# A change to a kernel

A Trainium2 kernel in raw Bass. Each change is traced through the code before it is run; then its result is given, and at the end why.

## The inputs

From the reference program:

~~~python
kernel_name = 'mk_seq_postln_d1_jaxref_r8_ce12b5'
_drawn_inputs = setup_inputs
def setup_inputs(seed: int=0):
    np.random.seed(seed)
    _w = jnp.asarray
    def _L0_attn_setup():
        import jax, jax.numpy as jnp
        import numpy as np
        LN_EPS = 1e-05
        DENOM_EPS = 1e-06
        NUM_HEADS = 16
        def _layer_norm(x, gamma, beta):
            mu = jnp.mean(x, axis=-1, keepdims=True)
            var = jnp.mean(jnp.square(x - mu), axis=-1, keepdims=True)
            return (x - mu) * jax.lax.rsqrt(var + LN_EPS) * gamma + beta
        key = jax.random.key(seed)
        k1, k2, k3 = jax.random.split(key, 3)
        B, L, D = (4, 512, 128)
        x = jax.random.normal(k1, (B, L, D), dtype=jnp.float32)
        gamma = jnp.ones((D,), dtype=jnp.float32)
        beta = jnp.zeros((D,), dtype=jnp.float32)
        Wqkv = jax.random.normal(k2, (D, 3 * D), dtype=jnp.float32) / np.sqrt(D)
        Wout = jax.random.normal(k3, (D, D), dtype=jnp.float32) / np.sqrt(D)
        return {'x': x, 'gamma': gamma, 'beta': beta, 'Wqkv': Wqkv, 'Wout': Wout}
    _L0_attn_in = _L0_attn_setup()
    def _L0_ffn_setup():
        import jax, jax.numpy as jnp
        import numpy as np
        B, S, D, E, F = (2, 256, 128, 14, 256)
        key = jax.random.key(seed)
        k = jax.random.split(key, 4)
        h = jax.random.normal(k[0], (B, S, D), dtype=jnp.float32)
        router_w = jax.random.normal(k[1], (D, E), dtype=jnp.float32) * 0.02
        w1 = jax.random.uniform(k[2], (E, D, F), dtype=jnp.float32, minval=-1.0, maxval=1.0) * float(np.sqrt(6.0 / D))
        w2 = jax.random.uniform(k[3], (E, F, D), dtype=jnp.float32, minval=-1.0, maxval=1.0) * float(np.sqrt(6.0 / F))
        b1 = jnp.zeros((E, F), dtype=jnp.float32)
        b2 = jnp.zeros((E, D), dtype=jnp.float32)
        return {'h': h, 'router_w': router_w, 'w1': w1, 'b1': b1, 'w2': w2, 'b2': b2}
    _L0_ffn_in = _L0_ffn_setup()
    _d = {'L0_attn_x': _L0_attn_in['x'], 'L0_attn_gamma': _L0_attn_in['gamma'], 'L0_attn_beta': _L0_attn_in['beta'], 'L0_attn_Wqkv': _L0_attn_in['Wqkv'], 'L0_attn_Wout': _L0_attn_in['Wout'], 'L0_ffn_router_w': _L0_ffn_in['router_w'], 'L0_ffn_w1': _L0_ffn_in['w1'], 'L0_ffn_b1': _L0_ffn_in['b1'], 'L0_ffn_w2': _L0_ffn_in['w2'], 'L0_ffn_b2': _L0_ffn_in['b2']}
    _x0 = _d['L0_attn_x']
    _d['L0_attn_x'] = jax.random.normal(jax.random.fold_in(jax.random.key(seed), 1), (2, 1024, 128), dtype=_x0.dtype)
    del _x0
    return _d
def setup_inputs(seed=0):
    import zlib
    import numpy as np
    out = dict(_drawn_inputs(seed))
    spreads = {'L0_attn_gamma': (1.0, 0.6),
     'L0_attn_beta': (0.0, 0.1),
     'L0_ffn_b1': (0.0, 0.784),
     'L0_ffn_b2': (0.0, 0.769)}
    factors = {}
    for name, (base, spread) in spreads.items():
        noise = np.random.default_rng([zlib.crc32(name.encode()), seed]).standard_normal(out[name].shape)
        drawn = base * np.exp(spread * noise) if base else spread * noise
        out[name] = jnp.asarray(drawn.astype(out[name].dtype))
    for name, factor in factors.items():
        out[name] = (out[name] * factor).astype(out[name].dtype)
    return out
~~~

## The kernel

This version passes the check below. Parts that the changes do not touch are left out, as marked.

~~~python
from contextlib import ExitStack
import concourse.bass as bass
from concourse import mybir
F32 = mybir.dt.float32
BF16 = mybir.dt.bfloat16
F16 = mybir.dt.float16
I32 = mybir.dt.int32
ALU = mybir.AluOpType
ACT = mybir.ActivationFunctionType
AX = mybir.AxisListType.X
P = 128
D = 128
H, HD = 16, 8
E, F = 14, 256
B, S = 2, 1024
NT = B * S // P
C = 4
NC = NT // C
CB = NC // B
JB = S // P
FC = F // P
# ... lines 22 to 25 left out
U = 4
NP = NT + E - 1
TE = NT + 1
DL = D + E
# ... lines 30 to 43 left out
def build(nc, x, gamma, beta, wqkv, wout, router_w, w1, b1, w2, b2, out):
    with ExitStack() as ctx:
        def sb(name, shape, dt=F32):
            return ctx.enter_context(nc.sbuf_tensor(name, shape, dt))
        def ps(name, shape):
            return ctx.enter_context(nc.psum_tensor(name, shape, F32))
        def sem(name):
            return ctx.enter_context(nc.semaphore(name))
        x1_rows = nc.dram_tensor("x1_rows", [B * S, ROW], F32, kind="Internal").ap()
        out_rows = out.rearrange("b s d -> (b s) d")
        ident = sb("ident", [P, P])
        before = sb("before", [P, P], BF16)
        ones = sb("ones", [P, P], BF16)
        head_mask = sb("head_mask", [P, H])
# ... lines 58 to 64 left out
        col_i = sb("col_i", [P, P], I32)
        col_no = sb("col_no", [P, P], BF16)
        token_i = sb("token_i", [P, NT], I32)
# ... lines 68 to 79 stand in the diff
        vec_cols = sb("vec_cols", [P, E * FC + 2])
        w1_sb = sb("w1_sb", [P, E, WB])
        w2_sb = sb("w2_sb", [P, E, FC, D])
# ... lines 83 to 86 left out
        x_sb = sb("x_sb", [P, NT, D])
        stats = sb("stats", [P, NT, 6])
        mv = sb("mv", [P, NT, 2])
        var2 = sb("var2", [P, NT])
# ... lines 91 to 104 stand in the diff
        q_t = sb("q_t", [P, NT, P])
# ... lines 106 to 113 stand in the diff
        qs_t = sb("qs_t", [P, NT, P])
        from_x = sb("from_x", [P, NT, E])
        lg = sb("lg", [P, NT, E])
# ... lines 117 to 154 left out
        ps_t = ps("ps_t", [P, C, P])
        ps_r = ps("ps_r", [P, C * P])
        ps_q = ps("ps_q", [P, C * P])
        ps_k = ps("ps_k", [P, C, 2 * P])
        ps_a = ps("ps_a", [P, 512])
        ps_o = ps("ps_o", [P, C, 2 * P])
        ps_vec = ps_a[:, 0:E * FC + 2]
# ... lines 162 to 177 stand in the diff
        ps_xt = [ps_t[:, 0, :], ps_r[:, 0:P]]
        ps_h = [ps_q[:, 0:FC * P].rearrange("p (c n) -> p c n", c=FC),
                ps_k[:, 2, 0:FC * P].rearrange("p (c n) -> p c n", c=FC)]
        ps_y = [ps_o[:, 0, 0:D], ps_o[:, 2, 0:D]]
        x_in = [sem(f"x_in{c}") for c in range(NC)]
        vec_in, wqkv_in, wout_in, rw_in = sem("vec_in"), sem("wqkv_in"), sem("wout_in"), sem("rw_in")
        w1_in, w2_in, b2_in, b2k_in = sem("w1_in"), sem("w2_in"), sem("b2_in"), sem("b2k_in")
        pool_c = sem("pool_c")
        filler_ok = sem("filler_ok")
        rc_ps, rc_ok = sem("rc_ps"), sem("rc_ok")
        wot_ps, wot_ok, wor_ps, wor_ok = sem("wot_ps"), sem("wot_ok"), sem("wor_ps"), sem("wor_ok")
        vec_ps, vec_ok, b1_ok = sem("vec_ps"), sem("vec_ok"), sem("b1_ok")
        consts_ok = sem("consts_ok")
        b2_s, b2_split, b2k_zero = sem("b2_s"), sem("b2_split"), sem("b2k_zero")
        eps_zero, eps_ok = sem("eps_zero"), sem("eps_ok")
        dve_s = sem("dve_s")
# ... lines 194 to 206 stand in the diff
        x1_ok = sem("x1_ok")
        chosen_ok, lower_ok = sem("chosen_ok"), sem("lower_ok")
        below_ok, eexp_ok = sem("below_ok"), sem("eexp_ok")
# ... lines 210 to 217 left out
        h_ps, hid_ok, y_ps, y_free = sem("h_ps"), sem("hid_ok"), sem("y_ps"), sem("y_free")
        y_ok, st3_ok, mv3_ok = sem("y_ok"), sem("st3_ok"), sem("mv3_ok")
        w1_cur_in = [sem(f"w1_cur_in{k}") for k in range(U)]
# ... lines 221 to 228 stand in the diff
                                                            skip_runtime_bounds_check_because=KNOWN)[1]
        def tile_of(j, e):
            return nc.s_assert_within(j - e[j], max(0, j - (E - 1)), min(j, NT - 1),
                                      skip_runtime_bounds_check_because=KNOWN)
        @block.sync
        def _(sp):
            def load_x(c):
                b, h = c // CB, c % CB
                src = x[b].rearrange("(p j) d -> p j d", j=JB)[:, C * h:C * h + C, :]
                sp.dma_start(x_sb[:, C * c:C * c + C, :], src).then_inc(x_in[c], 16)
            load_x(0)
            load_x(1)
# ... lines 241 to 246 stand in the diff
            sp.wait_ge(b2k_zero, 1)
            for i in range(3):
                sp.dma_start(b2_k[i:i + 1, :], b2_part[:, i, :]).then_inc(b2k_in, 16)
            def store_x1(c):
                b, h = c // CB, c % CB
                sp.wait_ge(x1_ok, C * c + C)
                sp.wait_ge(weight_ok, c // CB + 1)
                dst = x1_rows.rearrange("(b p j) d -> b p j d", b=B, j=JB)[b][:, C * h:C * h + C, :]
                sp.dma_start(dst, rows[:, C * c:C * c + C, :]).then_inc(x1_out, 16)
            def load_w1(j):
                if j >= U:
                    sp.wait_ge(hid_ok, 2 * (j - U) + 2)
# ... lines 259 to 262 left out
            sp.wait_ge(w1_in, 16)
            sp.wait_ge(b1_ok, 1)
            sp.wait_ge(steps_ok, 1)
# ... lines 266 to 270 left out
        def _(pool):
# ... lines 272 to 274 left out
            pool.wait_ge(pool_c, P_IDENT0)
            pool.affine_select(out=ident[:], in_=ident[:], compare_op=ALU.not_equal, fill=1.0, base=0,
                               pattern=[[-1, P]], channel_multiplier=1).then_inc(pool_c, 1)
            pool.wait_ge(pool_c, P_IDENT)
            pool.tensor_scalar(cen_r[:, 0:D], ident[:], -1.0 / D, None, ALU.add).then_inc(pool_c, 1)
            pool.memset(exponent[:], -0.5).then_inc(pool_c, 1)
            pool.memset(head_mask[:], 1.0).then_inc(pool_c, 1)
            pool.wait_ge(pool_c, P_HM0)
            pool.affine_select(out=head_mask[:], in_=head_mask[:], compare_op=ALU.is_ge, fill=0.0, base=0,
                               pattern=[[-HD, H]], channel_multiplier=1).then_inc(pool_c, 1)
            pool.wait_ge(pool_c, P_HM1)
            pool.affine_select(out=head_mask[:], in_=head_mask[:], compare_op=ALU.is_ge, fill=0.0, base=HD - 1,
                               pattern=[[HD, H]], channel_multiplier=-1).then_inc(pool_c, 1)
            pool.wait_ge(pool_c, P_HEAD)
            pool.tensor_copy(blocks[:], head_mask[:].unsqueeze(2).to_broadcast([P, H, HD])).then_inc(pool_c, 1)
            def power(out_, in_, done):
                pool.tensor_tensor(out_, in_, exponent[:, 0:in_.shape[1]], ALU.pow).then_inc(done, 1)
            def rstd_1(c):
                pool.wait_ge(ve_ok, c + 1)
# ... lines 294 to 304 stand in the diff
                pool.tensor_scalar(neg2m[:], mv[:, :, 0], -2.0, None, ALU.mult).then_inc(neg2m_ok, 1)
                pool.tensor_scalar(neg2m_s[:], mv[:, :, 0], -2.0 * ROOT_D, None, ALU.mult).then_inc(neg2m_ok, 1)
            def split_b2():
# ... lines 308 to 310 left out
                pool.tensor_tensor(b2_rest[:, 0, :], b2_rows[:], b2_part[:, 0, :], ALU.subtract).then_inc(b2_s, 1)
# ... lines 312 to 314 left out
                pool.tensor_tensor(b2_rest[:, 1, :], b2_rest[:, 0, :], b2_part[:, 1, :], ALU.subtract).then_inc(b2_s, 1)
# ... lines 316 to 318 left out
            def first_biases():
                pool.wait_ge(w1_in, 16)
                pool.wait_ge(vec_ok, 1)
                pool.tensor_copy(w1_sb[:, :, F:WB],
                                 vec_cols[:, 0:E * FC].rearrange("p (e c) -> p e c", c=FC)).then_inc(b1_ok, 1)
            def rstd_2(c):
                o = slice(C * c, C * c + C)
                pool.wait_ge(var2_ok, C * c + C)
                pool.tensor_scalar(ve2[:, o], var2[:, o], LN_EPS, None, ALU.add).then_inc(ve2_ok, 1)
                pool.wait_ge(ve2_ok, c + 1)
# ... lines 329 to 344 stand in the diff
                               pattern=[[1, P]], channel_multiplier=-1).then_inc(pool_c, 1)
            pool.iota(prio_i[:], pattern=[[-1, E]], base=E, channel_multiplier=0).then_inc(pool_c, 1)
            pool.iota(step_i[:], pattern=[[-1, E]], base=0, channel_multiplier=1).then_inc(pool_c, 1)
            pool.iota(slot_i[:], pattern=[[P, NT]], base=0, channel_multiplier=1).then_inc(pool_c, 1)
            pool.iota(col_i[:], pattern=[[1, P]], base=0, channel_multiplier=0).then_inc(pool_c, 1)
            for b in range(B):
                t = pool.iota(token_i[:, b * JB:(b + 1) * JB], pattern=[[1, JB]], base=b * S, channel_multiplier=JB)
            t.then_inc(pool_c, 1)
            split_b2()
            first_biases()
            for c in range(NC):
                rstd_2(c)
            last_token = pool.to_reg(B * S - 1)
            pool.wait_ge(x1_out, 16 * NC)
# ... lines 359 to 366 left out
            for j in range(NP + BEHIND):
# ... lines 368 to 371 left out
                for t in applied_at(j):
                    stored += 1
                    pool.wait_ge(y_ok, stored)
                    pool.indirect_dma_start(out_rows, bass.IndirectOffsetOnAxis(ap=source[:, t:t + 1], axis=0),
                                            res[:, t, :], None, bounds_check=last_token,
# ... lines 377 to 387 stand in the diff
                act.copy(vec_cols[:], ps_vec).then_inc(vec_ok, 1)
                act.wait_ge(vec_ok, 1)
# ... lines 390 to 414 stand in the diff
            def widen(c):
                o = slice(c * C * P, (c + 1) * C * P)
                act.wait_ge(rden_ok, c + 1)
                act.copy(q_exp[:, o].rearrange("p (a e) -> p a e", e=HD),
                         rden[:, C * c:C * c + C, :].rearrange("p i h -> p (i h)").unsqueeze(2)
                         .to_broadcast([P, C * H, HD])).then_inc(wide_ok, 1)
            def squares(c):
                act.wait_ge(pre_ok, c + 1)
                act.wait_ge(neg2m_ok, 2)
                for t in range(C * c, C * c + C):
                    act.activation(rows[:, t, 0:D], pre[:, t, :], ACT.Square, bias=neg2m_s[:, t:t + 1], scale=ROOT_D,
                                   accum_out=var2[:, t:t + 1]).then_inc(var2_ok, 1)
            def eexp(p):
                o = slice(PT * p, PT * p + PT)
                act.wait_ge(below_ok, p + 1)
                act.activation(e_exp[:, o, :], scaled[:, o, :], ACT.Exp).then_inc(eexp_ok, 1)
            def x1(c):
                act.wait_ge(shift2_ok, c + 1)
                for t in range(C * c, C * c + C):
                    act.activation(rows[:, t, 0:D], pre[:, t, :], ACT.Identity, bias=shift2[:, t:t + 1],
# ... lines 435 to 473 stand in the diff
            x1(3)
            def tile_t(t):
                act.wait_ge(px_ps, t + 1)
                act.copy(xs_t[:, t, :], ps_xt[t % 2]).then_inc(px_ok, 1)
            def gelu(j, k):
                act.wait_ge(h_ps, j + 1)
                for c in range(FC):
                    act.activation(hid[:, k, c, :], ps_h[j % 2][:, c, :], ACT.Gelu,
                                   bias=w1_cur[:, k, F + c:F + c + 1]).then_inc(hid_ok, 1)
            def apply(t):
                act.wait_ge(shift3_ok, group_of(t) + 1)
                act.activation(res[:, t, :], acc[:, t, 0:D], ACT.Identity, bias=shift3[:, t:t + 1],
                               scale=rstd3[:, t:t + 1]).then_inc(y_ok, 1)
# ... lines 487 to 498 left out
        def _(dve):
            links = [0]
            def link(ins):
                links[0] += 1
                ins.then_inc(dve_s, 1)
                dve.wait_ge(dve_s, links[0])
# ... lines 505 to 510 left out
            def constants():
                dve.wait_ge(pool_c, P_TOKENS)
                dve.tensor_copy(prio[:], prio_i[:]).then_inc(consts_ok, 1)
                dve.tensor_copy(slot_no[:], slot_i[:]).then_inc(consts_ok, 1)
                dve.tensor_copy(col_no[:], col_i[:]).then_inc(consts_ok, 1)
                dve.tensor_copy(token_no[:], token_i[:]).then_inc(consts_ok, 1)
                dve.tensor_scalar(far[:], step_i[:], float(NT - 1), float(4 * NT), ALU.is_ge,
                                  ALU.mult).then_inc(consts_ok, 1)
                dve.memset(after_b[:, :, E:E + 1], 0.0).then_inc(consts_ok, 1)
# ... lines 520 to 525 stand in the diff
                for row, part in EPS_PARTS:
                    dve.memset(eps_k[row:row + 1, :], part).then_inc(eps_ok, 1)
            def stats1(c):
                dve.wait_ge(x_in[c], 16)
                ts = range(C * c, C * c + C)
                for t in ts:
                    last = dve.bn_stats(stats[:, t, :], x_sb[:, t, :])
                link(last)
                for t in ts:
                    last = dve.bn_aggr(mv[:, t, :], stats[:, t, :])
                last.then_inc(mv_ok, 1)
                dve.wait_ge(mv_ok, c + 1)
                dve.tensor_scalar(ve[:, C * c:C * c + C], mv[:, C * c:C * c + C, 1], LN_EPS, None,
                                  ALU.add).then_inc(ve_ok, 1)
# ... lines 540 to 545 stand in the diff
            def elu_q(c):
                o = slice(c * C * P, (c + 1) * C * P)
                dve.wait_ge(q_act, 2 * c + 2)
                dve.scalar_tensor_tensor(out=q_t[:, C * c:C * c + C, :].rearrange("p i n -> p (i n)"), in0=q_exp[:, o],
                                         scalar=1.0, in1=q_pos[:, o], op0=ALU.min, op1=ALU.add).then_inc(q_ok, 1)
            def elu_k(c):
                o = slice(C * c, C * c + C)
                dve.wait_ge(k_act, 2 * c + 2)
                dve.scalar_tensor_tensor(out=k_sb[:, o, :], in0=k_exp[:, o, :], scalar=1.0, in1=k_pos[:, o, :],
# ... lines 555 to 575 stand in the diff
                dve.tensor_tensor(qs_t[:, o, :].rearrange("p i n -> p (i n)"), q_t[:, o, :].rearrange("p i n -> p (i n)"),
                                  r_of(c), ALU.mult).then_inc(qs_ok, 1)
            def attended(c):
                o = slice(C * c, C * c + C)
                dve.wait_ge(wo_ps, c + 1)
                dve.tensor_tensor(lg[:, o, :], ps_o[:, :, D:DL], from_x[:, o, :], ALU.add).then_inc(lg_ok, 1)
                dve.scalar_tensor_tensor(out=pre[:, o, :], in0=x_sb[:, o, :], scalar=2.0, in1=ps_o[:, :, 0:D],
                                         op0=ALU.mult, op1=ALU.add).then_inc(pre_ok, 1)
            def route(p):
                o = slice(PT * p, PT * p + PT)
                prio_b = prio[:].unsqueeze(1).to_broadcast([P, PT, E])
                top_b = top[:, o].unsqueeze(2).to_broadcast([P, PT, E])
                dve.wait_ge(lg_ok, CB * p + CB)
# ... lines 589 to 606 left out
            def place():
# ... lines 608 to 616 left out
                dve.tensor_tensor(ids[:], in_tile[:], token_no[:].unsqueeze(2).to_broadcast([P, NT, NT]),
                                  ALU.mult).then_inc(ids_ok, 1)
# ... lines 619 to 621 left out
            def steps():
                link(dve.tensor_copy(begin_i[:], ps_rank[:, NT, :]))
                link(dve.tensor_scalar(btile_i[:], begin_i[:], 7, None, ALU.logical_shift_right))
                link(dve.tensor_tensor(begun[:, 1:E], btile_i[:, 1:E], step_e[:, 1:E], ALU.is_le))
                dve.tensor_reduce(count[:], begun[:, 1:E], AX, ALU.add).then_inc(count_ok, 1)
# ... lines 627 to 629 left out
            def owned():
                link(dve.tensor_tensor(after_b[:, :, 0:E], begin_i[:].unsqueeze(1).to_broadcast([P, NT, E]),
                                       slot_no[:].unsqueeze(2).to_broadcast([P, NT, E]), ALU.is_le))
                link(dve.tensor_tensor(owner[:], after_b[:, :, 0:E], after_b[:, :, 1:E + 1], ALU.subtract))
# ... lines 634 to 670 stand in the diff
            attended(2)
            attended(3)
# ... lines 673 to 685 left out
            def weighted(t):
                dve.wait_ge(acc_in[t], 16)
                dve.tensor_scalar(share[:, t, :], owner[:, t, :], acc[:, t, D:D + 1], None,
                                  ALU.mult).then_inc(share_ok, 1)
            def add(j):
# ... lines 691 to 703 left out
            for j in range(NP + BEHIND):
# ... lines 705 to 718 left out
                for start, end in GROUPS:
                    if t == end - 1:
                        dve.wait_ge(mv3_ok, end)
                        dve.tensor_scalar(ve3[:, start:end], mv3[:, start:end, 1], LN_EPS, None,
                                          ALU.add).then_inc(ve3_ok, 1)
        @block.tensor
        def _(pe):
# ... lines 726 to 740 stand in the diff
                pe.wait_ge(rw_in, 16)
                mm(ps_rc, cen_r[:, 0:D], rw_sb[:]).then_inc(rc_ps, 1)
            def weights_turn():
# ... lines 744 to 809 stand in the diff
                for i in range(C):
                    last = pe.transpose(r_of(c)[:, i * P:i * P + P], q_exp[:, (C * c + i) * P:(C * c + i + 1) * P], ident[:])
                last.then_inc(rt_ps, 1)
            def attend(c):
                pe.wait_ge(qs_ok, c + 1)
                pe.wait_ge(m_ok, c // CB + 1)
                if c:
# ... lines 817 to 823 stand in the diff
            def ranks(p):
                pe.wait_ge(lower_ok, p + 1)
                pe.wait_ge(chosen_ok, p + 1)
# ... lines 827 to 833 stand in the diff
                        mm(ps_rank[:, t + 1:NT, :], ones[:], chosen[:, t:t + 1, :].to_broadcast([P, NT - 1 - t, E]),
                           False, False)
                mm(ps_rank[:, PT * p:PT * p + PT, :], before[:], chosen[:, PT * p:PT * p + PT, :],
                   False, p == NPAIR - 1).then_inc(rk_ps, 1)
            def invert():
                pe.wait_ge(ids_ok, 1)
                pe.wait_ge(m_ok, B)
                for t in range(NT):
                    pe.wait_ge(spot_ok, t + 1)
                    last = mm(ps_src, at_spot[:, t, :], ids[:, t, :], t == 0, t == NT - 1)
                last.then_inc(src_ps, 1)
            def keep_busy(bank, n):
                for i in range(n):
                    mm(bank, ones[:], nothing[:])
            idle_k = ps_k[:, 2, 0:240]
            idle_q = ps_q[:, 0:240]
            pe.wait_ge(filler_ok, 2)
            keep_busy(idle_k, 16)
# ... lines 852 to 896 stand in the diff
            keep_busy(idle_q, 10)
            ranks(1)
            keep_busy(idle_q, 14)
            invert()
            keep_busy(idle_q, 4)
            pe.wait_ge(count_ok, 1)
            pe.wait_ge(qs_ok, NC)
            mm(ps_row, count[:], ident[:, 0:32]).then_inc(row_ps, 1)
            def turn(t):
# ... lines 906 to 908 left out
                pe.transpose(ps_xt[t % 2], acc[:, t, 0:D], ident[:]).then_inc(px_ps, 1)
            def hidden(j):
# ... lines 911 to 913 left out
                for c in range(FC):
                    last = mm(ps_h[j % 2][:, c, :], w1_cur[:, j % U, c * P:(c + 1) * P], tile)
# ... lines 916 to 954 left out
~~~

## The check

Each version is built for the chip and then run in the instruction-level simulator with its race detector on. The run must end, and the outputs must be finite and agree with the reference within bounds. A version can fail by a data race, a semaphore race, a deadlock, NaN or inf, wrong values, a read of memory that it has not written, or a refusal by the build. The simulator fills memory that was never written with NaN and refuses most reads of bytes that still belong to an earlier tile. The race detector takes semaphore waits and drains, with what follows from them, as order. Queue order serves between TensorE's matmuls and transposes, except in the row-tile case below; on another engine it does not order a compute instruction's write after an earlier compute instruction's read, whatever the distance. It also counts as data races, when nothing orders them, two engines on one PSUM bank and 32-partition quadrant, reads included; two matmuls from different row tiles of one tiling mode into one bank and quadrant; and two Pool instructions in which different Q7 cores both read or both write the same 16 partitions, the cores being counted from each operand's start partition. A wait on an engine's compute instruction covers its earlier compute instructions. Most reads of SBUF or PSUM bytes last written under another tensor's name are refused, padding included.

## Change 1, to the kernel above

~~~diff
--- before.py
+++ after.py
@@ -68,12 +68,19 @@
         token_no = sb("token_no", [P, NT])
         wqkv_sb = sb("wqkv_sb", [P, 3 * D])
         cen_r = sb("cen_r", [P, DL])
+        wk_r = sb("wk_r", [P, DL])
+        wqv_g = sb("wqv_g", [P, 2, D])
+        bq = sb("bq", [P, 1])
+        bv = sb("bv", [1, D])
+        bk_high = sb("bk_high", [P, D], BF16)
+        bk_mid = sb("bk_mid", [P, D], BF16)
+        bk_rest = sb("bk_rest", [P, 2, D])
+        bk_k = sb("bk_k", [P, 2, DL], BF16)
         wo_r = sb("wo_r", [P, DL])
         wo_sb = sb("wo_sb", [P, D])
         wo_t = sb("wo_t", [P, D])
         rw_sb = sb("rw_sb", [P, E])
-        eps_k = sb("eps_k", [P, C * H], BF16)
-        one_col = sb("one_col", [P, 1])
+        eps_k = sb("eps_k", [P, C * P], BF16)
         blocks = sb("blocks", [P, H, HD])
         nothing = sb("nothing", [P, 240], BF16)
         vec_rows = sb("vec_rows", [E * FC + 2, P])
@@ -91,14 +98,14 @@
         ve2 = sb("ve2", [P, NT])
         ve = sb("ve", [P, NT])
         rstd = sb("rstd", [P, NT])
+        shift = sb("shift", [P, NT])
         neg2m = sb("neg2m", [P, NT])
         neg2m_s = sb("neg2m_s", [P, NT])
         rstd2 = sb("rstd2", [P, NT])
         shift2 = sb("shift2", [P, NT])
         exponent = sb("exponent", [P, C])
         std = sb("std", [P, NT])
-        xn = sb("xn", [P, NT, D])
-        xh_t = sb("xh_t", [P, NT, P])
+        xn = sb("xn", [P, NT, D + 1])
         xn_t = sb("xn_t", [P, NT, P])
         q_exp = sb("q_exp", [P, NT * P])
         q_pos = sb("q_pos", [P, NT * P])
@@ -106,8 +113,10 @@
         k_parts = sb("k_parts", [P, 2 * NT, D])
         k_exp, k_pos = k_parts[:, 0:NT, :], k_parts[:, NT:2 * NT, :]
         k_sb = sb("k_sb", [P, NT, D])
-        v_sb = sb("v_sb", [P, NT, D])
-        ks_h = sb("ks_h", [P, B, H])
+        a_sb = sb("a_sb", [P, B, D + 1])
+        at_sb = sb("at_sb", [P, B, D])
+        ks_row = sb("ks_row", [1, B, D])
+        ks_w = sb("ks_w", [P, B, D])
         kv_t = sb("kv_t", [P, B, D])
         m_sb = sb("m_sb", [P, B, DL])
         rden = sb("rden", [P, NT, H])
@@ -162,16 +171,15 @@
         ps_rc = ps_o[:, 0, 0:E]
         ps_wot = ps_o[:, 2, 0:D]
         ps_wor = ps_o[:, 0, 0:DL]
+        ps_bkv = ps_r[:, 0:2 * D]
+        ps_bq = ps_r[:, 2 * D:2 * D + 1]
+        ps_sum = ps_a[:, 0:D + 1]
+        ps_at = ps_a[:, 132:132 + D]
+        ps_ksr = ps_a[0:1, 260:260 + D]
         ps_kvt = ps_a[:, 0:D]
-        ps_ks = ps_a[:, D:D + 1]
         ps_m = ps_a[:, 132:132 + DL]
-        def t_of(c):
-            return ps_r[:].rearrange("p (i n) -> p i n", n=P) if c % 2 else ps_t[:]
         def r_of(c):
             return ps_t[:].rearrange("p i n -> p (i n)") if c % 2 else ps_r[:]
-        def res_of(c):
-            bank = ps_o[:, 0, :] if c % 2 else ps_o[:, 2, :]
-            return bank[:, 0:C * E].rearrange("p (i e) -> p i e", e=E)
         ps_rank = ps_k[:, 0:2, :].rearrange("p i n -> p (i n)")[:, 0:TE * E].rearrange("p (t e) -> p t e", e=E)
         ps_src = ps_a[:, 0:NT]
         ps_row = ps_t[0:1, 1, 0:32]
@@ -194,13 +202,15 @@
         ve_ok, rstd_ok = sem("ve_ok"), sem("rstd_ok")
         var2_ok, ve2_ok, rstd2_ok, shift2_ok = sem("var2_ok"), sem("ve2_ok"), sem("rstd2_ok"), sem("shift2_ok")
         ve3_ok, rstd3_ok, shift3_ok = sem("ve3_ok"), sem("rstd3_ok"), sem("shift3_ok")
-        mv_ok, std_ok, neg2m_ok = sem("mv_ok"), sem("std_ok"), sem("neg2m_ok")
+        mv_ok, std_ok, neg2m_ok, shift_ok, x_ones = sem("mv_ok"), sem("std_ok"), sem("neg2m_ok"), sem("shift_ok"), sem("x_ones")
         xn0_ok, xn_ok = sem("xn0_ok"), sem("xn_ok")
-        xt_ps, xt_ok, xh_ok = sem("xt_ps"), sem("xt_ok"), sem("xh_ok")
-        q_ps, k_ps, res_ps = sem("q_ps"), sem("k_ps"), sem("res_ps")
-        q_act, k_act, v_ok, from_x_ok = sem("q_act"), sem("k_act"), sem("v_ok"), sem("from_x_ok")
+        xt_ps, xt_ok = sem("xt_ps"), sem("xt_ok")
+        q_ps, k_ps = sem("q_ps"), sem("k_ps")
+        q_act, k_act, from_x_ok = sem("q_act"), sem("k_act"), sem("from_x_ok")
+        wg_ok, bias_ps, bias_ok, bk_zero, bk_ok = sem("wg_ok"), sem("bias_ps"), sem("bias_ok"), sem("bk_zero"), sem("bk_ok")
         q_ok, k_ok = sem("q_ok"), sem("k_ok")
-        sum_ps, ks_ok, kvt_ok = sem("sum_ps"), sem("ks_ok"), sem("kvt_ok")
+        sum_ps, sum_ok, ks_ok = sem("sum_ps"), sem("sum_ok"), sem("ks_ok")
+        at_ps, at_ok, kvt_ps, kvt_ok = sem("at_ps"), sem("at_ok"), sem("kvt_ps"), sem("kvt_ok")
         m_ps, m_ok = sem("m_ps"), sem("m_ok")
         den_ps, rden_ok, wide_ok, rt_ps, qs_ok = sem("den_ps"), sem("rden_ok"), sem("wide_ok"), sem("rt_ps"), sem("qs_ok")
         wo_ps, pre_ok, lg_ok = sem("wo_ps"), sem("pre_ok"), sem("lg_ok")
@@ -221,8 +231,8 @@
         out_in = sem("out_in")
         block = ctx.enter_context(nc.Block())
         N_CONSTS = 7
-        (P_IDENT0, P_IDENT, P_CEN, P_EXPONENT, P_HM0, P_HM1, P_HEAD, P_BLOCKS, P_ONE_COL, P_BEF0, P_BEFORE,
-         P_PRIO, P_STEP, P_SLOT, P_COL, P_TOKENS) = range(1, 17)
+        (P_IDENT0, P_IDENT, P_CEN, P_EXPONENT, P_HM0, P_HM1, P_HEAD, P_BLOCKS, P_BEF0, P_BEFORE,
+         P_PRIO, P_STEP, P_SLOT, P_COL, P_TOKENS) = range(1, 16)
         def experts(engine):
             return nc.values_load_multi_w_load_instructions(step_row[0:1, 0:NP], engines=[engine.engine],
                                                             min_val=0, max_val=E - 1,
@@ -241,6 +251,10 @@
             load_x(2)
             load_x(3)
             sp.dma_start(wo_sb[:], wout).then_inc(wout_in, 16)
+            for c in range(NC):
+                sp.wait_ge(x_in[c], 16)
+            sp.wait_ge(wqkv_in, 16)
+            sp.wait_ge(rw_in, 16)
             sp.dma_start(w1_sb[:, :, 0:F], w1.rearrange("e d f -> d e f")).then_inc(w1_in, 16)
             sp.dma_start(w2_sb[:], w2.rearrange("e (c f) d -> f e c d", f=P)).then_inc(w2_in, 16)
             sp.wait_ge(b2_split, 1)
@@ -294,11 +308,10 @@
                 power(rstd[:, C * c:C * c + C], ve[:, C * c:C * c + C], rstd_ok)
             def norm1(c):
                 pool.wait_ge(x_in[c], 16)
-                pool.wait_ge(mv_ok, c + 1)
-                pool.wait_ge(rstd_ok, c + 1)
+                pool.wait_ge(shift_ok, 1)
                 for t in range(C * c, C * c + C):
-                    pool.tensor_scalar(xn[:, t, :], x_sb[:, t, :], mv[:, t, 0:1], rstd[:, t:t + 1],
-                                       ALU.subtract, ALU.mult).then_inc(xn_ok, 1)
+                    pool.tensor_scalar(xn[:, t, 0:D], x_sb[:, t, :], rstd[:, t:t + 1], shift[:, t:t + 1],
+                                       ALU.mult, ALU.add).then_inc(xn_ok, 1)
             def spreads():
                 pool.wait_ge(rstd_ok, NC)
                 pool.tensor_tensor(std[:], ve[:], rstd[:], ALU.mult).then_inc(std_ok, 1)
@@ -329,16 +342,14 @@
                 power(rstd2[:, o], ve2[:, o], rstd2_ok)
                 pool.wait_ge(rstd2_ok, c + 1)
                 pool.tensor_tensor(shift2[:, o], neg2m[:, o], rstd2[:, o], ALU.mult).then_inc(shift2_ok, 1)
+            pool.memset(xn[:, :, D:D + 1], 1.0).then_inc(x_ones, 1)
             pool.wait_ge(pool_c, P_EXPONENT)
             rstd_1(0)
             rstd_1(1)
-            norm1(1)
             rstd_1(2)
-            norm1(2)
             rstd_1(3)
+            spreads()
             norm1(3)
-            spreads()
-            pool.memset(one_col[:], 1.0).then_inc(pool_c, 1)
             pool.memset(before[:], 1.0).then_inc(pool_c, 1)
             pool.wait_ge(pool_c, P_BEF0)
             pool.affine_select(out=before[:], in_=before[:], compare_op=ALU.is_gt, fill=0.0, base=0,
@@ -377,11 +388,11 @@
                                             oob_is_err=False).then_inc(out_in, 16)
         @block.scalar
         def _(act):
+            act.dma_start(wqkv_sb[:], wqkv).then_inc(wqkv_in, 16)
+            act.dma_start(rw_sb[:], router_w).then_inc(rw_in, 16)
             act.dma_start(vec_rows[E * FC:E * FC + 1, :], gamma.rearrange("(a d) -> a d", a=1)).then_inc(vec_in, 16)
             act.dma_start(vec_rows[E * FC + 1:E * FC + 2, :], beta.rearrange("(a d) -> a d", a=1)).then_inc(vec_in, 16)
             act.dma_start(vec_rows[0:E * FC, :], b1.rearrange("e (c f) -> (e c) f", c=FC)).then_inc(vec_in, 16)
-            act.dma_start(wqkv_sb[:], wqkv).then_inc(wqkv_in, 16)
-            act.dma_start(rw_sb[:], router_w).then_inc(rw_in, 16)
             act.dma_start(b2_rows[:], b2).then_inc(b2_in, 16)
             def vectors():
                 act.wait_ge(vec_ps, 1)
@@ -390,25 +401,38 @@
             def router_weights():
                 act.wait_ge(wot_ps, 1)
                 act.copy(wo_t[:], ps_wot).then_inc(wot_ok, 1)
+            def scale_weights():
+                act.wait_ge(wqkv_in, 16)
+                gamma_col = vec_cols[:, E * FC:E * FC + 1]
+                act.mul(wk_r[:, 0:D], wqkv_sb[:, D:2 * D], gamma_col).then_inc(wg_ok, 1)
+                act.mul(wqv_g[:, 0, :], wqkv_sb[:, 0:D], gamma_col).then_inc(wg_ok, 1)
+                act.mul(wqv_g[:, 1, :], wqkv_sb[:, 2 * D:3 * D], gamma_col).then_inc(wg_ok, 1)
+            def biases():
+                act.wait_ge(bk_ok, 3)
+                act.copy(bq[:], ps_bq).then_inc(bias_ok, 1)
+                act.copy(bv[:], ps_bkv[0:1, D:2 * D]).then_inc(bias_ok, 1)
             def xt(c):
                 act.wait_ge(xt_ps, c + 1)
-                act.activation(xn_t[:, C * c:C * c + C, :], t_of(c), ACT.Identity,
-                               bias=vec_cols[:, E * FC + 1:E * FC + 2],
-                               scale=vec_cols[:, E * FC:E * FC + 1]).then_inc(xt_ok, 1)
-            def xh(c):
-                act.copy(xh_t[:, C * c:C * c + C, :], t_of(c)).then_inc(xh_ok, 1)
+                act.copy(xn_t[:, C * c:C * c + C, :], ps_t[:]).then_inc(xt_ok, 1)
             def q(c):
                 o = slice(c * C * P, (c + 1) * C * P)
                 act.wait_ge(q_ps, c + 1)
-                act.activation(q_exp[:, o], ps_q[:], ACT.Exp).then_inc(q_act, 1)
-                act.activation(q_pos[:, o], ps_q[:], ACT.Relu).then_inc(q_act, 1)
+                if c == 0:
+                    act.wait_ge(bias_ok, 2)
+                act.activation(q_exp[:, o], ps_q[:], ACT.Exp, bias=bq[:]).then_inc(q_act, 1)
+                act.activation(q_pos[:, o], ps_q[:], ACT.Relu, bias=bq[:]).then_inc(q_act, 1)
             def k(c):
                 o = slice(C * c, C * c + C)
                 act.wait_ge(k_ps, c + 1)
                 act.activation(k_exp[:, o, :], ps_k[:, :, 0:D], ACT.Exp).then_inc(k_act, 1)
                 act.activation(k_pos[:, o, :], ps_k[:, :, 0:D], ACT.Relu).then_inc(k_act, 1)
-            def v(c):
-                act.copy(v_sb[:, C * c:C * c + C, :], ps_k[:, :, D:2 * D]).then_inc(v_ok, 1)
+            def sums(b):
+                act.wait_ge(sum_ps, b + 1)
+                act.copy(a_sb[:, b, :], ps_sum).then_inc(sum_ok, 1)
+            def sums_t(b):
+                act.wait_ge(at_ps, b + 1)
+                act.copy(at_sb[:, b, :], ps_at).then_inc(at_ok, 1)
+                act.copy(ks_row[:, b, :], ps_ksr).then_inc(at_ok, 1)
             def heads_out(b):
                 act.wait_ge(m_ps, b + 1)
                 act.copy(m_sb[:, b, :], ps_m).then_inc(m_ok, 1)
@@ -435,39 +459,37 @@
                                    scale=rstd2[:, t:t + 1]).then_inc(x1_ok, 1)
             act.preload_act_table(ACT.Exp)
             vectors()
+            scale_weights()
+            biases()
             xt(0)
             router_weights()
             xt(1)
             k(0)
-            v(0)
-            xh(0)
-            k(1)
-            v(1)
-            xh(1)
             q(0)
             xt(2)
-            xh(2)
+            k(1)
             q(1)
             xt(3)
-            xh(3)
+            k(2)
+            sums(0)
+            sums_t(0)
             heads_out(0)
+            k(3)
             widen(0)
+            q(2)
             widen(1)
-            k(2)
-            v(2)
-            q(2)
-            k(3)
-            v(3)
+            sums(1)
+            sums_t(1)
             q(3)
             heads_out(1)
             widen(2)
             widen(3)
             squares(0)
             squares(1)
-            x1(0)
             squares(2)
             squares(3)
             eexp(0)
+            x1(0)
             x1(1)
             eexp(1)
             x1(2)
@@ -520,6 +542,28 @@
                 dve.wait_ge(consts_ok, N_CONSTS - 1)
                 dve.tensor_tensor(step_e[:], far[:], step_i[:], ALU.add).then_inc(consts_ok, 1)
                 dve.wait_ge(consts_ok, N_CONSTS)
+            def apply1(c):
+                dve.wait_ge(rstd_ok, c + 1)
+                for t in range(C * c, C * c + C):
+                    dve.tensor_scalar(xn[:, t, 0:D], x_sb[:, t, :], mv[:, t, 0:1], rstd[:, t:t + 1],
+                                      ALU.subtract, ALU.mult).then_inc(xn0_ok, 1)
+            def shift1(c):
+                o = slice(C * c, C * c + C)
+                dve.wait_ge(rstd_ok, c + 1)
+                dve.scalar_tensor_tensor(out=shift[:, o], in0=mv[:, o, 0], scalar=-1.0, in1=rstd[:, o],
+                                         op0=ALU.mult, op1=ALU.mult).then_inc(shift_ok, 1)
+            def key_bias():
+                dve.memset(bk_k[:], 0.0).then_inc(bk_zero, 1)
+                dve.wait_ge(bias_ps, 2)
+                bk = ps_bkv[:, 0:D]
+                link(dve.tensor_copy(bk_high[:], bk))
+                link(dve.tensor_tensor(bk_rest[:, 0, :], bk, bk_high[:], ALU.subtract))
+                link(dve.tensor_copy(bk_mid[:], bk_rest[:, 0, :]))
+                dve.tensor_tensor(bk_rest[:, 1, :], bk_rest[:, 0, :], bk_mid[:], ALU.subtract).then_inc(bk_zero, 1)
+                dve.wait_ge(bk_zero, 2)
+                for row, part in ((0, bk_high[0:1, :]), (32, bk_mid[32:33, :]), (64, bk_rest[64:65, 1, :])):
+                    dve.tensor_copy(bk_k[row:row + 1, :, 0:D],
+                                    part.unsqueeze(1).to_broadcast([1, 2, D])).then_inc(bk_ok, 1)
             def eps_parts():
                 dve.memset(eps_k[:], 0.0).then_inc(eps_zero, 1)
                 dve.wait_ge(eps_zero, 1)
@@ -540,6 +584,7 @@
             def router_centred():
                 dve.wait_ge(rc_ps, 1)
                 dve.tensor_copy(cen_r[:, D:DL], ps_rc).then_inc(rc_ok, 1)
+                dve.tensor_copy(wk_r[:, D:DL], ps_rc).then_inc(rc_ok, 1)
             def router_out():
                 dve.wait_ge(wor_ps, 1)
                 dve.tensor_copy(wo_r[:], ps_wor).then_inc(wor_ok, 1)
@@ -555,21 +600,24 @@
                                          op0=ALU.min, op1=ALU.add).then_inc(k_ok, 1)
             def logits_x(c):
                 o = slice(C * c, C * c + C)
-                dve.wait_ge(res_ps, c + 1)
-                dve.wait_ge(std_ok, 1)
-                dve.scalar_tensor_tensor(out=from_x[:, o, :], in0=res_of(c), scalar=2.0,
+                if c == 0:
+                    dve.wait_ge(std_ok, 1)
+                dve.scalar_tensor_tensor(out=from_x[:, o, :], in0=ps_k[:, :, D:DL], scalar=2.0,
                                          in1=std[:, o].unsqueeze(2).to_broadcast([P, C, E]),
                                          op0=ALU.mult, op1=ALU.mult).then_inc(from_x_ok, 1)
+            def key_sums(b):
+                dve.wait_ge(sum_ok, b + 1)
+                dve.wait_ge(pool_c, P_BLOCKS)
+                dve.tensor_scalar(ks_w[:, b, :], blocks[:].rearrange("p h e -> p (h e)"), a_sb[:, b, D:D + 1], None,
+                                  ALU.mult).then_inc(ks_ok, 1)
             def own_heads(b):
-                dve.wait_ge(sum_ps, b + 1)
-                dve.wait_ge(pool_c, P_BLOCKS)
-                dve.tensor_scalar(ks_h[:, b, :], head_mask[:], ps_ks, None, ALU.mult).then_inc(ks_ok, 1)
+                dve.wait_ge(kvt_ps, b + 1)
                 dve.tensor_tensor(kv_t[:, b, :], ps_kvt, blocks[:].rearrange("p h e -> p (h e)"),
                                   ALU.mult).then_inc(kvt_ok, 1)
             def denominators(c):
                 dve.wait_ge(den_ps, c + 1)
                 dve.reciprocal(rden[:, C * c:C * c + C, :].rearrange("p i h -> p (i h)"),
-                               r_of(c)[:, 0:C * H]).then_inc(rden_ok, 1)
+                               r_of(c).rearrange("p (a e) -> p a e", e=HD)[:, :, 0]).then_inc(rden_ok, 1)
             def divide(c):
                 o = slice(C * c, C * c + C)
                 dve.wait_ge(rt_ps, c + 1)
@@ -634,37 +682,40 @@
             eps_parts()
             stats1(0)
             stats1(1)
-            dve.wait_ge(rstd_ok, 1)
-            for t in range(C):
-                dve.tensor_scalar(xn[:, t, :], x_sb[:, t, :], mv[:, t, 0:1], rstd[:, t:t + 1],
-                                  ALU.subtract, ALU.mult).then_inc(xn0_ok, 1)
+            apply1(0)
+            key_bias()
+            apply1(1)
             router_centred()
             stats1(2)
             stats1(3)
+            apply1(2)
+            shift1(3)
             router_out()
             elu_k(0)
+            logits_x(0)
             elu_k(1)
+            logits_x(1)
             elu_q(0)
+            key_sums(0)
+            elu_k(2)
+            logits_x(2)
+            elu_q(1)
             own_heads(0)
-            elu_q(1)
             denominators(0)
-            logits_x(0)
-            logits_x(1)
             denominators(1)
+            elu_k(3)
+            logits_x(3)
             divide(0)
-            logits_x(2)
-            logits_x(3)
             divide(1)
-            elu_k(2)
-            constants()
+            elu_q(2)
+            key_sums(1)
             attended(0)
-            elu_q(2)
-            elu_k(3)
-            attended(1)
             own_heads(1)
             elu_q(3)
+            attended(1)
             denominators(2)
             denominators(3)
+            constants()
             route(0)
             divide(2)
             divide(3)
@@ -726,15 +777,14 @@
             def mm(o, l, r, start=True, stop=True):
                 return pe.matmul(o, l, r, start=start, stop=stop)
             def tr_x(c):
+                if c < NC - 1:
+                    pe.wait_ge(xn0_ok, C * c + C)
+                else:
+                    pe.wait_ge(xn_ok, C)
                 if c:
-                    pe.wait_ge(xn_ok, C * c)
-                else:
-                    pe.wait_ge(xn0_ok, C)
-                if c >= 2:
-                    pe.wait_ge(xt_ok, c - 1)
-                    pe.wait_ge(xh_ok, c - 1)
+                    pe.wait_ge(xt_ok, c)
                 for i in range(C):
-                    last = pe.transpose(t_of(c)[:, i, :], xn[:, C * c + i, :], ident[:])
+                    last = pe.transpose(ps_t[:, i, :], xn[:, C * c + i, 0:D], ident[:])
                 last.then_inc(xt_ps, 1)
             def router_centre():
                 pe.wait_ge(pool_c, P_CEN)
@@ -744,66 +794,75 @@
                 pe.wait_ge(wout_in, 16)
                 pe.transpose(ps_wot, wo_sb[:], ident[:]).then_inc(wot_ps, 1)
             def weights_router():
-                pe.wait_ge(rc_ok, 1)
+                pe.wait_ge(rc_ok, 2)
                 pe.wait_ge(wot_ok, 1)
                 mm(ps_wor, wo_t[:], cen_r[:]).then_inc(wor_ps, 1)
+            def biases():
+                beta_col = vec_cols[:, E * FC + 1:E * FC + 2]
+                pe.wait_ge(vec_ok, 1)
+                pe.wait_ge(wqkv_in, 16)
+                mm(ps_bkv, beta_col.to_broadcast([P, P]), wqkv_sb[:, D:3 * D]).then_inc(bias_ps, 1)
+                mm(ps_bq, wqkv_sb[:, 0:D], beta_col).then_inc(bias_ps, 1)
             def proj_q(c):
                 pe.wait_ge(xt_ok, c + 1)
+                pe.wait_ge(wg_ok, 2)
                 if c:
                     pe.wait_ge(q_act, 2 * c)
-                mm(ps_q[:], wqkv_sb[:, 0:D], xn_t[:, C * c:C * c + C, :].rearrange("p i n -> p (i n)")).then_inc(q_ps, 1)
-            def proj_kv(c):
+                mm(ps_q[:], wqv_g[:, 0, :], xn_t[:, C * c:C * c + C, :].rearrange("p i n -> p (i n)")).then_inc(q_ps, 1)
+            def proj_k(c):
                 pe.wait_ge(xt_ok, c + 1)
                 if c:
-                    pe.wait_ge(v_ok, c)
+                    pe.wait_ge(from_x_ok, c)
                     pe.wait_ge(k_act, 2 * c)
-                for i in range(C):
-                    last = mm(ps_k[:, i, :], xn_t[:, C * c + i, :], wqkv_sb[:, D:3 * D])
+                else:
+                    pe.wait_ge(wg_ok, 1)
+                    pe.wait_ge(rc_ok, 2)
+                    pe.wait_ge(bk_ok, 3)
+                    pe.wait_ge(bk_zero, 2)
+                for b in range(2):
+                    mm(ps_k[:, 2 * b:2 * b + 2, 0:DL], ones[:], bk_k[:], True, False)
+                    for i in range(2):
+                        last = mm(ps_k[:, 2 * b + i, 0:DL], xn_t[:, C * c + 2 * b + i, :], wk_r[:], False, i == 1)
                 last.then_inc(k_ps, 1)
-            def residual(c):
-                pe.wait_ge(xh_ok, c + 1)
-                pe.wait_ge(wor_ok, 1)
-                if c >= 2:
-                    pe.wait_ge(from_x_ok, c - 1)
-                for i in range(C):
-                    last = mm(res_of(c)[:, i, :], xh_t[:, C * c + i, :], cen_r[:, D:DL])
-                last.then_inc(res_ps, 1)
-            def sum_kv(c):
+            def sum_k(c):
                 if c == 0:
+                    pe.wait_ge(x_ones, 1)
                     pe.wait_ge(vec_ok, 1)
-                    pe.wait_ge(pool_c, P_ONE_COL)
                 elif c == CB:
                     pe.wait_ge(m_ok, 1)
-                if c % CB == 0:
-                    mm(ps_a[:, 0:D + 1], ones[:], nothing[:, 0:D + 1], True, False)
                 pe.wait_ge(k_ok, c + 1)
-                pe.wait_ge(v_ok, c + 1)
                 for t in range(C * c, C * c + C):
-                    mm(ps_kvt, v_sb[:, t, :], k_sb[:, t, :], False, False)
-                    last = mm(ps_ks, k_sb[:, t, :], one_col[:], False, t % JB == JB - 1)
+                    last = mm(ps_sum, k_sb[:, t, :], xn[:, t, :], t % JB == 0, t % JB == JB - 1)
                 if c % CB == CB - 1:
                     last.then_inc(sum_ps, 1)
+            def turn_sums(b):
+                pe.wait_ge(sum_ok, b + 1)
+                pe.transpose(ps_at, a_sb[:, b, 0:D], ident[:])
+                pe.transpose(ps_ksr, a_sb[:, b, D:D + 1], ident[:]).then_inc(at_ps, 1)
+            def keys_values(b):
+                pe.wait_ge(at_ok, 2 * b + 2)
+                pe.wait_ge(wg_ok, 3)
+                pe.wait_ge(bias_ok, 2)
+                mm(ps_kvt, wqv_g[:, 1, :], at_sb[:, b, :], True, False)
+                mm(ps_kvt, bv[:], ks_row[:, b, :], False, True).then_inc(kvt_ps, 1)
             def values_out(b):
                 pe.wait_ge(kvt_ok, b + 1)
-                pe.wait_ge(ks_ok, b + 1)
                 pe.wait_ge(wor_ok, 1)
                 mm(ps_m, kv_t[:, b, :], wo_r[:]).then_inc(m_ps, 1)
             def den_eps(c):
                 if c == 0:
                     pe.wait_ge(eps_ok, len(EPS_PARTS))
-                if c < 2:
+                    pe.wait_ge(bias_ok, 2)
+                elif c == 1:
                     pe.wait_ge(xt_ok, NC)
-                    pe.wait_ge(xh_ok, NC)
                 else:
                     pe.wait_ge(qs_ok, c - 1)
-                mm(r_of(c)[:, 0:C * H], ones[:], eps_k[:], True, False)
+                mm(r_of(c), ones[:], eps_k[:], True, False)
             def den(c):
-                den_eps(c)
                 pe.wait_ge(ks_ok, c // CB + 1)
                 pe.wait_ge(q_ok, c + 1)
-                den_c = r_of(c)[:, 0:C * H]
                 for i in range(C):
-                    last = mm(den_c[:, H * i:H * i + H], q_t[:, C * c + i, :], ks_h[:, c // CB, :], False, i == C - 1)
+                    last = mm(r_of(c)[:, P * i:P * i + P], q_t[:, C * c + i, :], ks_w[:, c // CB, :], False, i == C - 1)
                 last.then_inc(den_ps, 1)
             def turn_den(c):
                 pe.wait_ge(wide_ok, c + 1)
@@ -817,7 +876,7 @@
                     pe.wait_ge(pre_ok, c)
                     pe.wait_ge(lg_ok, c)
                 else:
-                    pe.wait_ge(from_x_ok, NC)
+                    pe.wait_ge(wor_ok, 1)
                 for i in range(C):
                     last = mm(ps_o[:, i, 0:DL], qs_t[:, C * c + i, :], m_sb[:, c // CB, :])
                 last.then_inc(wo_ps, 1)
@@ -827,7 +886,7 @@
                 if p == 0:
                     pe.wait_ge(pool_c, P_BEFORE)
                     pe.wait_ge(k_act, 2 * NC)
-                    pe.wait_ge(v_ok, NC)
+                    pe.wait_ge(from_x_ok, NC)
                 for t in range(PT * p, PT * p + PT):
                     mm(ps_rank, ones[:], lower[:, t:t + 1, :].to_broadcast([P, TE, E]), t == 0, False)
                     if t + 1 < NT:
@@ -852,45 +911,50 @@
             pe.wait_ge(pool_c, P_IDENT)
             pe.wait_ge(vec_in, 48)
             pe.transpose(ps_vec, vec_rows[:], ident[0:E * FC + 2, 0:E * FC + 2]).then_inc(vec_ps, 1)
-            keep_busy(idle_k, 6)
             router_centre()
-            keep_busy(idle_k, 6)
-            tr_x(0)
+            keep_busy(idle_k, 4)
+            biases()
             weights_turn()
             keep_busy(idle_k, 4)
+            tr_x(0)
+            weights_router()
+            keep_busy(idle_k, 2)
             tr_x(1)
-            pe.wait_ge(wqkv_in, 16)
-            proj_kv(0)
-            weights_router()
+            proj_k(0)
             proj_q(0)
             tr_x(2)
-            proj_kv(1)
-            sum_kv(0)
+            proj_k(1)
+            sum_k(0)
             proj_q(1)
             tr_x(3)
-            sum_kv(1)
-            residual(0)
-            residual(1)
+            proj_k(2)
+            sum_k(1)
+            den_eps(0)
+            den_eps(1)
+            proj_q(2)
+            turn_sums(0)
+            den(0)
+            keys_values(0)
+            den(1)
             values_out(0)
-            den(0)
-            den(1)
-            proj_kv(2)
-            residual(2)
+            proj_k(3)
             turn_den(0)
-            residual(3)
+            sum_k(2)
             turn_den(1)
-            proj_q(2)
-            sum_kv(2)
+            proj_q(3)
             attend(0)
-            proj_kv(3)
+            sum_k(3)
             attend(1)
-            proj_q(3)
-            sum_kv(3)
+            turn_sums(1)
+            den_eps(2)
+            den(2)
+            keys_values(1)
+            den_eps(3)
+            den(3)
             values_out(1)
-            den(2)
-            den(3)
+            keep_busy(idle_q, 4)
+            turn_den(2)
             ranks(0)
-            turn_den(2)
             turn_den(3)
             attend(2)
             attend(3)
~~~

### Trace

1. Hunks, in order.
- Buffers: new `wk_r`, `wqv_g`, `bq`, `bv`, `bk_*`, `shift`, `a_sb`, `at_sb`, `ks_row`, `ks_w`. `eps_k` widens to C*P, `xn` to D+1. `xh_t`, `v_sb`, `ks_h`, `one_col` go.
- PSUM views: `ps_bkv`/`ps_bq` in `ps_r`; `ps_sum`, `ps_at`, `ps_ksr` in `ps_a`; `t_of`, `res_of`, `ps_ks` go.
- Semaphores: `shift_ok`, `x_ones`, `wg_ok`, `bias_*`, `bk_*`, `sum_ok`, `at_*`, `kvt_ps` added. `pool_c` names renumbered to 15.
- SP: waits before the w1 load.
- Pool: ones column of `xn`, `norm1` only for chunk 3, `spreads` earlier.
- ACT: DMA order, `scale_weights`, `biases`, plain `xt`, biased `q`, `sums`, `sums_t`, new order.
- DVE: `apply1`, `shift1`, `key_bias`, second router copy, `logits_x` from `ps_k`, `key_sums`, strided reciprocal, new order.
- PE: `biases`, `proj_k`, `sum_k`, `turn_sums`, `keys_values`, split `den_eps`, new order.

2. Space and counts. Two 8 KiB buffers leave; the additions come to a little over 9 KiB per partition, so the use falls. `pool_c`: eight increments through `blocks`, then before twice, prio, step, slot, col, token: 8+2+5 = 15, matching `range(1, 16)`.

3. Who writes all of `xn`? `apply1(0..2)` on DVE gives `xn0_ok` 4, 8, 12; `tr_x(c)` waits `C*c + C`, the same. Chunk 3 comes from Pool, and `tr_x(3)` waits `xn_ok` 4. Column D comes from the Pool memset, awaited by `pe.wait_ge(x_ones, 1)`. The Pool memset and the DVE writes touch disjoint bytes. `norm1(3)` waits only `shift_ok` 1 and `x_in`, yet reads `rstd`; `shift1(3)` had waited `rstd_ok` 4, and `spreads` waits it too. Value: x*rstd + (-mu*rstd), correct.

4. Bias products. `mm(ps_bkv, beta_col.to_broadcast, wqkv[:, D:3D])` puts the k and v biases on every row, columns 0:256; `ps_bq` is column 256 of the same bank. Does its start flag damage `ps_bkv`? The Trainium skill's PSUM page says that only written-bits are cleared, not data, and nothing accumulates there afterwards. DVE reads after `bias_ps` 2, ACT reads after `bk_ok` 3, so DVE and ACT do not share the bank at once. `den_eps(0)` reuses `ps_r` after `bias_ok` 2, which follows both readers.

5. `bk_k`. The memset raises `bk_zero` to 1; the three links order high, rest0, mid; rest1 raises it to 2 and is awaited. Rows 0, 32, 64 are copied partition to same partition, with `bk_ok` reaching 3. PE waits `bk_ok` 3. Ones times these rows gives high+mid+rest; columns D:DL stay zero. Both operands are bf16.

6. `proj_k` accumulation. For b=0 the start matmul covers `ps_k[:, 0:2, 0:142]`, 284 columns inside one 2 KiB bank, then i=0,1 add without start. For b=1 it is the other bank. No second start falls inside a bank's group. `wk_r` columns 0:D need `wg_ok` 1, D:DL need `rc_ok` 2; both are awaited. Is from_x still the same? x-hat times the centred router, times 2*std, matches the old `xh_t` product.

7. Readers of `ps_k`. ACT reads k twice, DVE `elu_k(c)` waits `k_act` 2c+2, and only then does `logits_x(c)` read the PSUM. Hence no ACT/DVE collision, and PE's write is behind it through `k_ps`. The next `proj_k` waits `from_x_ok` c and `k_act` 2c; `ranks(0)` waits `from_x_ok` 4.

8. `ps_a` chain, batch 0. `sum_k(0)`, t=0 with start, through t=7 in `sum_k(1)`; PE work between goes to `ps_q`, `ps_t`, `ps_k`, so the bits stay. ACT copies after `sum_ps` 1; transposes wait `sum_ok` 1; ACT copies both results, `at_ok` 2; `keys_values(0)` waits 2; DVE reads after `kvt_ps` 1; `values_out` waits `kvt_ok` 1; `sum_k(2)` waits `m_ok` 1. Batch 1 repeats with `sum_ok` 2, `at_ok` 4. `ps_vec` was freed by `vec_ok`. Every owner is fenced.

9. Algebra. `ps_sum[k, d]` = sum k·xhat, column D the key sum. The transpose gives [d, k]; `wqv_g[:, 1, :]` as stationary gives [v, k]; `bv` against `ks_row`, both [1, 128] on partition 0, adds bv[v]*ksum[k]. Would the K=1 matmul clash with the 128-row one in the bank? Both start at row 0 and are not two different row tiles of one mode. The sum equals the old v^T k.

10. Denominator. `ks_w[p, (h e)]` = block mask times ksum, so each head's value appears eight times; `[:, :, 0]` of 64 groups fits `rden`'s 4*16. `eps_k` has 512 columns, one bank, and the `den` matmuls add to it. `den_eps(1)` takes `ps_t` after `xt_ok` 4; chunks 2 and 3 wait `qs_ok` 1 and 2. Between `den_eps(0)` and `den(0)` nothing starts in `ps_r`. `key_sums` is covered by `ks_ok`.

11. q bias: `ps_bq` is [d, 1] on partitions and q is laid out with d on partitions; `q(0)` waits `bias_ok` 2. `proj_q` waits `wg_ok` 2. Gamma is folded by rows of the weights, the right axis.

12. Removed waits in `ps_o`. `weights_router` overwrites `ps_rc` after both DVE copies (`rc_ok` 2). `attend(0)` waits `wor_ok`; `wot_ok` was awaited earlier on PE. `keep_busy(idle_q, 4)` follows `den(3)`, whose `q_ok` 4 implies `q_act` 8.

13. Deadlock, early. ACT `biases` waits `bk_ok` 3, from DVE `key_bias`, which needs PE `biases`, placed before `tr_x(0)` and needing only `vec_ok` and the load. `weights_router` needs `rc_ok` 2 (DVE after `apply1(1)`) and `wot_ok` (ACT after `xt(0)`, fed by `tr_x(0)` earlier). `proj_k(1)` needs `logits_x(0)`, needing `std_ok`; Pool gives it once `ve_ok` is 4, all before DVE `router_out`.

14. Deadlock, middle. ACT `sums(0)` follows `k(2)`; `proj_k(2)` needs `from_x_ok` 2, given before DVE reaches `key_sums(0)`. `den(1)` needs `elu_q(1)`, ahead of `own_heads(0)`. `values_out(0)`, then `proj_k(3)`, feed ACT `heads_out(0)`, `k(3)`. `turn_den(1)` needs `widen(1)`, after `q(2)`, whose `q_ps` 3 is already up.

15. Deadlock, late. `key_sums(1)` needs `sum_k(3)`, which precedes `attend(1)`; `attend(1)` needs `attended(0)`, just after it. `own_heads(1)` needs `keys_values(1)`, which needs `sums_t(1)`, before `q(3)`. `den(3)` needs `elu_q(3)`, fed by `q(3)`. `ranks(0)` before `turn_den(3)` needs `route(0)`, and DVE runs that before `divide(2)`. The middle of `route` is left out; `eexp(0)` already stood behind `squares(3)`, so its place relative to `route` is not worsened. `constants` precedes `route(0)`, which uses `prio`.

16. Weighing: no fault is found. The riskiest new access is the DVE read of `ps_k[:, :, D:DL]` beside ACT's reads of the same banks, closed by `dve.wait_ge(k_act, 2 * c + 2)`; next is the shared `ps_a` bank, closed by `sum_ok`, `at_ok`, `kvt_ok` and `m_ok`. Remaining doubt lies in left-out lines and in rounding that could move a routing choice. The forecast is a pass.

Verdict before the run: it passes the check (chance of passing: 84 in 100).

### Result

The version passed the check.

## Why change 1 passed

A near version deadlocked:

~~~text
DeadlockException: Deadlock detected!
simulate(): machine quiescent with 31 timeline(s) still parked — deadlock:
  core 0 I-1918: parked on SemWait { wait: SyncWait { sync_type: semaphore, id: 152, ant_name: Some("from_x_ok"), wait_mode: sem_ge_imm, wait_value: Some(1), wait_reg: None }, receive_overhead_ns: 12 }
  core 0 I-436: parked on SemWait { wait: SyncWait { sync_type: semaphore, id: 132, ant_name: Some("var2_ok"), wait_mode: sem_ge_imm, wait_value: Some(4), wait_reg: None }, receive_overhead_ns: 35 }
[cut]
~~~

From that version to this one:

~~~diff
--- before.py
+++ after.py
@@ -349,6 +349,6 @@
             rstd_1(2)
             rstd_1(3)
+            spreads()
             norm1(3)
-            spreads()
             pool.memset(before[:], 1.0).then_inc(pool_c, 1)
             pool.wait_ge(pool_c, P_BEF0)
@@ -693,18 +693,18 @@
             router_out()
             elu_k(0)
+            logits_x(0)
             elu_k(1)
+            logits_x(1)
             elu_q(0)
             key_sums(0)
-            logits_x(0)
-            logits_x(1)
             elu_k(2)
+            logits_x(2)
+            elu_q(1)
             own_heads(0)
-            elu_q(1)
-            logits_x(2)
             denominators(0)
             denominators(1)
             elu_k(3)
+            logits_x(3)
             divide(0)
-            logits_x(3)
             divide(1)
             elu_q(2)
~~~

The easiest place to break was the new feedback through `ps_k`. `proj_k(1)` on the tensor queue now waits `from_x_ok` 1, because `logits_x(0)` reads `ps_k[:, :, D:DL]` and must finish before the bank is overwritten. The DVE queue gives that increment only if `logits_x(0)` stands before `elu_k(1)`, and this version places it there.

The near version ran `elu_k(1)`, `elu_q(0)` and `key_sums(0)` first. `elu_k(1)` waits `k_act` 4, which ACT gives in `k(1)`. `k(1)` waits `k_ps` 2, which comes from `proj_k(1)`, and that waits for `from_x_ok` 1, whose `logits_x(0)` sits behind `elu_k(1)`. The loop closes.

The message shows I-1918 parked on `from_x_ok` with value 1, which matches `proj_k(1)`. I-436, on `var2_ok` 4, is likely Pool's `rstd_2(0)`, starved downstream.

In this version `logits_x(0)` waits only `std_ok`, whose inputs are complete before `router_out()`. `logits_x(1)`, `logits_x(2)` and `logits_x(3)` likewise follow their own `elu_k`. Moving `spreads()` does not decide it, since `shift1(3)` already precedes `router_out()`. The rule is from the code: each queue runs in order, so a wait must not depend on an increment queued behind it.

On a chip. No chip run of this version is shown, and a pass in the simulator leaves that open.

The trace in hindsight. The forecast was right. Steps 13 and 14 carried it: they found `proj_k(1)` waiting on `logits_x(0)`, and `from_x_ok` 2 given "before DVE reaches `key_sums(0)`". Neither spelled out that `logits_x(0)` must precede `elu_k(1)`, and step 16 ranked the bank sharing, not this cycle, as the main risk.

Recounted: `pool_c` reaches 15, additions are 9340 bytes against 16384 leaving in the two large buffers, and each start matmul of `proj_k` covers 284 columns.

Step 15 rested on left-out `route` lines. The pass settles for the simulator that doubt, the routing rounding and the K=1 matmul of step 9.

To carry over. When a PSUM bank gains a second reader whose semaphore gates the next write, check in the reader's queue that its increment for chunk c stands before any wait that needs chunk c+1.
